# A change to a kernel

A Trainium2 kernel in raw Bass. Each change is traced through the code before it is run; then its result is given, and at the end why.

## The inputs

From the reference program:

~~~python
kernel_name = 'mk_conv_attn_hybrid_d2_conv_nchw256_r2_df0b41'
~~~

The reference program's inputs, by name, type and shape:

~~~text
x: float32 [4, 128, 32, 32]
L0_conv_wK: float32 [128, 128, 1, 1]
L0_conv_wQ: float32 [128, 128, 2, 2]
L0_conv_wV: float32 [128, 128, 2, 2]
L0_conv_q_w: float32 [128, 128]
L0_conv_q_b: float32 [128]
L0_conv_k_w: float32 [64, 128]
L0_conv_k_b: float32 [64]
L0_conv_v_w: float32 [64, 128]
L0_conv_v_b: float32 [64]
L0_conv_ln_g: float32 [128]
L0_conv_ln_b: float32 [128]
L0_conv_o_w: float32 [128, 128]
L0_conv_o_b: float32 [128]
L1_attn_W_q: float32 [128, 64]
L1_attn_W_k: float32 [128, 64]
L1_attn_W_v: float32 [128, 64]
L1_attn_W_o: float32 [64, 128]
L1_attn_b_o: float32 [128]
L1_ffn_router_w: float32 [8, 128]
L1_ffn_w1: float32 [8, 341, 128]
L1_ffn_w2: float32 [8, 128, 341]
L1_ffn_w3: float32 [8, 341, 128]
~~~

## The kernel

This version passes the check below. Parts that the changes do not touch are left out, as marked.

~~~python
from contextlib import ExitStack
import concourse.bass as bass
from concourse import mybir
F32 = mybir.dt.float32
F32R = mybir.dt.float32r
I32 = mybir.dt.int32
ALU = mybir.AluOpType
ACT = mybir.ActivationFunctionType
AX = mybir.AxisListType
P = 128
B, C, HW = 4, 128, 1024
NT = HW // P
HEADS, HD, KEYS = 4, 32, 256
U = 64
E, H = 8, 341
HC = 114
CHUNKS = 3
W_ROWS = ((0, 128), (128, 128), (256, 80), (336, 5))
W_CHUNKS = ((0, 128), (128, 128), (256, 85))
IMG_ROWS = 2 * HW
NB = 8
# ... lines 22 to 26 left out
FIRST_TILE = (0, 3 * 8, FULL_TILES[1], TILES)
assert FIRST_TILE[1] <= FULL_TILES[0]
MAX_TILES = max(b - a for a, b in zip(FIRST_TILE, FIRST_TILE[1:]))
PITCH = B * HW // P + 1
DUMMIES = E
SLOT_TILES = E * PITCH + DUMMIES
ROW = C + 2
# ... lines 34 to 36 left out
GROUP = 4
# ... lines 38 to 42 left out
PRE = "xn - kT0 kT1 qv0 qv1 K Q0 Q1 V"
# ... lines 44 to 52 left out
def overlay(base, *others):
    slots = base + [[] for _ in range(max(at + len(more) for at, more in others) - len(base))]
# ... lines 55 to 70 left out
FIRST = units(PRE, 0)
# ... lines 72 to 77 left out
def flat(slots):
    return [f for slot in slots for f in slot]
# ... lines 80 to 86 left out
def build(nc, a, out):
    ctx = ExitStack()
    with ctx:
# ... lines 90 to 95 left out
        ident = sb("ident", [P, P])
        ones = sb("ones", [P, P])
        spare = sb("spare", [P, 2])
        before = sb("before", [P, P])
        groups = sb("groups", [P, P])
# ... lines 101 to 103 left out
        router_in = sb("router_in", [E, C])
        rows_in = sb("rows_in", [1, 2, P])
        o_b = sb("o_b", [P, 1])
        o_bias = sb("o_bias", [P, 1])
        q_b = sb("q_b", [P, 1])
        k_b = sb("k_b", [P, 1])
        ln_g = sb("ln_g", [P, 1])
        ln_b = sb("ln_b", [P, 1])
        wK_T = sb("wK_T", [P, C])
        wQV_T = sb("wQV_T", [P, 4, 2, C])
        q_wT = sb("q_wT", [P, P])
        k_wT = sb("k_wT", [P, P])
        v_wT = sb("v_wT", [P, P])
        o_wT = sb("o_wT", [P, P])
        o_wTg = sb("o_wTg", [P, P])
        Wq2 = sb("Wq2", [P, P])
        Wk2 = sb("Wk2", [P, P])
        Wv2 = sb("Wv2", [P, P])
        Wo2 = sb("Wo2", [P, C])
        router_T = sb("router_T", [P, P])
        v_b_rows = sb("v_b_rows", [P, P])
        b_o_rows = sb("b_o_rows", [P, P])
        w13_T = sb("w13_T", [P, E, 2 * H])
        w2_T = sb("w2_T", [P, E, CHUNKS * C])
        x = sb("x", [P, B, HW])
        chan = sb("chan", [P, B, 2, 6])
        chan_mv = sb("chan_mv", [P, B, 2])
        grp = sb("grp", [P, B, 2])
# ... lines 132 to 138 stand in the diff
        STACK = 3 * HD
        QS, KH, KL = ([CQ[1 - k][:, i, :] for k in range(2)] for i in range(3))
        late = sb("late", [P, 6 * HW])
        V4 = sb("V4", [P, 2, 2, P])
        Vt = sb("Vt", [P, 2, NT, U])
        shared = sb("shared", [P, 4 * HW])
        probs = shared[:, 0:2 * HW].rearrange("p (i n) -> p i n", i=2)
        probsT = shared[:, 2 * HW:4 * HW].rearrange("p (i n) -> p i n", i=2)
# ... lines 147 to 154 stand in the diff
        tok = [t1[:, b * NT:(b + 1) * NT, :] for b in range(B)]
# ... lines 156 to 164 stand in the diff
        stats = sb("stats", [P, NT, 6])
        mv = sb("mv", [P, NT, 2])
# ... lines 167 to 186 left out
        tile_sum = sb("tile_sum", [P, MAX_TILES])
        tile_at = sb("tile_at", [P, MAX_TILES])
# ... lines 189 to 198 stand in the diff
        res = x[:, :, :].rearrange("p b (i n) -> p (b i) n", i=2)
        assert at <= 6 * HW
        hidT, at = carve(shared, 0, NC, CHUNKS * P)
        act_h, at = carve(shared, at, NC, H)
# ... lines 203 to 205 left out
        slots = nc.dram_tensor("slots", [SLOT_TILES * P, ROW], F32).ap()
        blank = nc.dram_tensor("blank", [DUMMIES * P, ROW], F32).ap()
        q_pass = nc.dram_tensor("q_pass", [B, 2, P, HW], F32).ap()
        k_pass = nc.dram_tensor("k_pass", [B, 2, P, KEYS], F32).ap()
# ... lines 210 to 216 stand in the diff
            r_exp_in r_exp r_cnt_in route_done table index_set pad_in init_z init_done dispatched0 dispatched1 xs_in0
            xs_in1 xs_in2 xs_in3 xs_in4 xs_in5 xs_in6 xs_in7 xsT_pe xsT_act h_pe silu_done hid_ready hT_pe
            hT_dve y_pe ys_ready ys_out0 ys_out1 ys_out2 ys_out3 ys_out4 ys_out5 ys_out6 ys_out7 y12_in0
            y12_in1 y12_in2 y12_in3 sum_step sum_ready fin_pe fin_act out_done0 out_done1 out_done2
            out_done3""".split()
        s = {n: sem(n) for n in names}
# ... lines 223 to 236 stand in the diff
        def tile(i):
            return slice(i * P, (i + 1) * P)
        def wait_if(eng, semaphore, value):
            if not (isinstance(value, int) and value <= 0):
                eng.wait_ge(semaphore, value)
# ... lines 242 to 256 left out
        def normed_of(f):
            if f[0][0] in "ctlo" and f[1] == 2:
                return pixels[:, :].rearrange("p (i c) -> p i c", i=NT)
# ... lines 260 to 267 stand in the diff
                    def slot(i):
                        n = SLOTS_OF_STEP * j + i
                        for f in inner[n] if n < len(inner) else []:
                            fill(*f)
                        if n == SLOTS_OF_STEP * NT - 1:
                            for f in flat(behind):
# ... lines 274 to 279 stand in the diff
        GROUPS = B * NT // 4
        GROUPS_A = 3 * NT // 4
        BODY = 2 * NB
# ... lines 283 to 288 left out
        def schedule(eng, stages, fill, combine):
# ... lines 290 to 311 left out
            for i in range(LOOP_TO, TILES + 2):
                step(i // NB, i % NB, i)
                added = i if eng is nc.vector else i - OUT_LAG
                if added in SUM_AFTER:
                    combine(SUM_AFTER[added])
# ... lines 317 to 335 stand in the diff
                wait_copied(sp, (f"Q{half}", b))
                sp.dma_start(q_pass[b].rearrange("k p t -> p k t")[:, :, r], staged_q[min(b, 1)][:, :, r]).then_inc(s[f"q_put{half}"], 16)
            def put_k(b):
                wait_copied(sp, ("K", b))
                sp.dma_start(k_pass[b].rearrange("k p t -> p k t"), staged_k[min(b, 1)]).then_inc(s["k_put"], 16)
            def stack_q(b, half):
                r = slice(half * 512, (half + 1) * 512)
                sp.wait_ge(s[f"q_put{half}"], 16 * (b + 1))
                for i, k in enumerate((0, 0, 1)):
                    sp.dma_start(CQ[CONV_SET[b]][i * HD:(i + 1) * HD, :, r].bitcast(F32),
                                 folded(q_pass[b, k])[:, :, r]).then_inc(s[f"q_stacked{half}"], 16)
            def stack_k(b):
                sp.wait_ge(s["k_put"], 16 * (b + 1))
# ... lines 349 to 360 stand in the diff
                wait_if(sp, s["sum_ready"], q - NS + 1)
                sp.dma_start(y12[:, q % NS, :, :], y_view[:, 4 * q:4 * q + 4, :]).then_inc(y12_in[q % NS], 16)
            def store(q):
                sp.wait_ge(s["fin_act"], q + 1)
                sp.dma_start(out_r[:, q // 2, (q % 2) * 512:(q % 2) * 512 + 512], res[:, q, :]).then_inc(s[f"out_done{q % NS}"], 16)
            def wait_outputs(n):
                for k in range(NB):
                    sp.wait_ge(ys_out[k], 16 * len(range(k, n, NB)))
            def load(n, q, k):
                wait_if(sp, ys_out[k], q * 16)
                i = bass.ds(n, 1) if not isinstance(n, int) else slice(n, n + 1)
                row = sp.value_load(tile_row[0:1, i], min_val=0, max_val=(SLOT_TILES - 1) * P)
                sp.dma_start(xs[:, k, :], slots[bass.ds(row, P), :]).then_inc(xs_in[k], 16)
# ... lines 374 to 376 left out
            def pad(w):
                row = sp.value_load(pad_row[0:1, w:w + 1], min_val=0, max_val=(SLOT_TILES - 1) * P)
                sp.dma_start(slots[bass.ds(row, P), :], blank[w * P:(w + 1) * P, :]).then_inc(s["pad_in"], 16)
            sp.wait_ge(s["init_done"], 16 * 2)
            sp.wait_ge(s["table"], 1)
            for b in range(2):
                sp.wait_ge(s[f"dispatched{b}"], 16 * 2 * NT)
            loads(0, FIRST_TILE[1])
            sp.wait_ge(s["table"], 2)
            sp.wait_ge(s["dispatched0"], 16 * 4 * NT)
# ... lines 387 to 391 left out
            sp.wait_ge(s["pad_in"], 16 * E)
            sp.wait_ge(s["dispatched1"], 16 * 4 * NT)
# ... lines 394 to 412 left out
                store(q)
            for k in range(NS):
# ... lines 415 to 435 stand in the diff
                           allow_small_or_imprecise_dtypes=True).then_inc(s["const_set"], 1)
            nc.gpsimd.iota(next_row[:, :], pattern=[[PITCH * P, E]], base=0, channel_multiplier=0,
                           allow_small_or_imprecise_dtypes=True).then_inc(s["const_set"], 1)
# ... lines 439 to 452 stand in the diff
                               channel_multiplier=2).then_inc(s["init_z"], 1)
            def dispatch(b, j):
                pool.indirect_dma_start(
                    slots, bass.IndirectOffsetOnAxis(pos_i[:, b % 2, j % 2, j // 2:j // 2 + 1], 0),
# ... lines 457 to 462 left out
            def fill(u, b):
                f = (u, b)
                if f in NORMS:
                    n = NORMS.index(f)
                    pool.wait_ge(s["norm_stats"], n + 1)
                    nc.gpsimd.tensor_scalar(rs_v[:, :], mv[:, :, 1], 1e-5, None, ALU.add).then_inc(s["norm_step"], 1)
                    pool.wait_ge(s["norm_step"], n + 1)
                    nc.gpsimd.tensor_tensor(rs_y[:, :], rs_v[:, :], minus_half[:, :], ALU.pow).then_inc(s["norm_rstd"], 1)
                elif u == "ta1":
                    pool.wait_ge(s["normed_ready"], 2 * norm_of(f) + 2)
                    t = tok[b][:, :, :]
                    nc.gpsimd.tensor_tensor(t, t, normed_of(f), ALU.add).then_inc(s["tok_ready"], 1)
                    pool.wait_ge(s["tok_ready"], 2 * before_it(f, "ta1") + 1)
                    nc.gpsimd.tensor_tensor(t, t, b_o_rows[:, :].unsqueeze(1).broadcast_to((P, NT, C)), ALU.add).then_inc(s["tok_ready"], 1)
                elif u[0] == "x" and u != "xn":
                    j = int(u[1], 16)
                    if j == 0:
                        if b >= 2:
                            pool.wait_ge(s[f"dispatched{b % 2}"], 16 * 2 * NT)
                            for k in range(2):
                                nc.gpsimd.iota(rows[k][:, (b % 2) * NT:(b % 2 + 1) * NT, C:C + 1].bitcast(I32),
                                               pattern=[[2 * P, NT]], base=b * IMG_ROWS + k, channel_multiplier=2).then_inc(s["index_set"], 1)
                            pool.wait_ge(s["index_set"], 2 * (b - 1))
                        pool.wait_ge(s["rows_set"], 2 * (b + 1))
                        pool.wait_ge(s["route_done"], b + 1)
                    dispatch(b, j)
            def step(g, slot):
                pool.wait_ge(s["scores_done"], g + 1)
                slot(0)
# ... lines 492 to 498 stand in the diff
                    fill(*f)
                if n >= ROUTED and n - ROUTED < 2 * NT:
                    fill(f"x{n - ROUTED:x}", 3)
# ... lines 502 to 504 left out
        def _(act):
            kv = lambda w: w.rearrange("(k d) e -> k d e", k=2)
            for k in range(2):
                for src, dst in ((a["L0_conv_k_w"], kw_in), (a["L0_conv_v_w"], vw_in)):
                    for g in range(2):
                        act.dma_start(dst[(2 * k + g) * HD:(2 * k + g + 1) * HD, :], kv(src)[k]).then_inc(s["w_in"], 16)
            col = lambda v: v.rearrange("(p a) -> p a", a=1)
            act.dma_start(q_b[:, :], col(a["L0_conv_q_b"])).then_inc(s["w_in"], 16)
            act.dma_start(o_b[:, :], col(a["L0_conv_o_b"])).then_inc(s["w_in"], 16)
            act.dma_start(ln_g[:, :], col(a["L0_conv_ln_g"])).then_inc(s["w_in"], 16)
            act.dma_start(ln_b[:, :], col(a["L0_conv_ln_b"])).then_inc(s["w_in"], 16)
            for k in range(2):
                for g in range(2):
# ... lines 518 to 534 stand in the diff
                wait_if(act, s["pt_done"], g - 1)
                wait_if(act, s["post_used"], g - 3)
# ... lines 537 to 546 left out
            def probs_copy(g):
                act.wait_ge(s["pt_done"], g + 1)
                wait_if(act, s["pv_done"], g - 1)
                act.activation(probsT[:, g % 2, CUT:HW], S[g % 2][:, CUT:HW], ACT.Copy).then_inc(s["ptB_copied"], 1)
            def out_copy(g):
                act.wait_ge(s["pv_done"], g + 1)
                wait_if(act, s["post_done"], g - 1)
                act.activation(outT[:, g % 2, :], OM[:, 0:P], ACT.Copy).then_inc(s["ot_copied"], 1)
# ... lines 555 to 566 left out
                    exps(g + 1)
            def tail():
# ... lines 569 to 576 stand in the diff
                half = int(u[-1]) if u[-1] in "01" else 0
                r = slice(half * 512, (half + 1) * 512)
                copied = lambda ins: ins.then_inc(s[f"fill_copied{bank_of(f)}"], 1)
                T = TOK_SET[b] if b < B else 0
# ... lines 581 to 595 left out
                elif u in ("Q0", "Q1"):
                    act.activation(staged_q[min(b, 1)][:, 0, r].bitcast(F32R), bank[:, :], ACT.Identity, bias=q_b[:, 0:1]).then_inc(s["hi_done"], 1)
                elif u == "K":
# ... lines 599 to 602 left out
                    act.activation(staged_k[min(b, 1)][:, 0, :].bitcast(F32R), bank[:, 0:KEYS], ACT.Identity, bias=k_b[:, 0:1]).then_inc(s["hi_done"], 1)
# ... lines 604 to 606 left out
                elif u in ("q0", "q1"):
                    act.activation(QS[T][:, r], bank[:, :], ACT.Copy).then_inc(s["hi_done"], 1)
                elif u in ("k0", "k1"):
                    act.activation(KH[T][:, r], bank[:, :], ACT.Copy).then_inc(s["hi_done"], 1)
                elif u in ("v0", "v1"):
# ... lines 612 to 618 stand in the diff
                    for k in range(2):
                        act.activation(rows[k][:, i:i + NT, 0:C], normed_of(f), ACT.Copy).then_inc(s["rows_set"], 1)
# ... lines 621 to 627 stand in the diff
                wait_if(act, s["h_pe"], n - (NC - 1))
                act.activation(xsT[:, k % NC, :], OM[:, 0:P], ACT.Copy).then_inc(s["xsT_act"], 1)
            def silu(n, q, k):
                act.wait_ge(s["h_pe"], n + 1)
                wait_if(act, s["hid_ready"], n - (NC - 1))
                act.activation(act_h[:, k % NC, :], S[k % 2][:, 0:H], ACT.Silu).then_inc(s["silu_done"], 1)
            def gate(n, q, k):
                act.wait_ge(s["y_pe"], n + 1)
                wait_if(act, ys_out[(k - NC) % NB], (q + (k - NC) // NB + 1) * 16)
                act.activation(ys[:, k % NC, :], PO[:, 0:P], ACT.Copy, scale=xs[:, k, C + 1:C + 2]).then_inc(s["ys_ready"], 1)
            def combine(q):
                act.wait_ge(s["fin_pe"], q + 1)
                act.activation(res[:, q, :], sum_bank(q)[:, :], ACT.Copy).then_inc(s["fin_act"], 1)
# ... lines 641 to 644 left out
        def _(dve):
            class Steps:
                def __init__(self, semaphore, base):
                    self.semaphore, self.base, self.n = semaphore, base, 0
                def __call__(self, ins):
                    ins.then_inc(self.semaphore, 1)
                    self.n += 1
                    dve.wait_ge(self.semaphore, self.base + self.n)
            def rsqrt(link, y, v, n, eps):
                h, t = rs_v[:, 0:n], rs_a[:, 0:n]
                link(nc.vector.tensor_scalar(h, v, eps, None, ALU.add))
                link(nc.vector.tensor_scalar(rs_i[:, 0:n], h.bitcast(I32), 1, None, ALU.logical_shift_right))
                link(nc.vector.tensor_scalar(y.bitcast(I32), rs_i[:, 0:n], -1.0, float(MAGIC), ALU.mult, ALU.add))
                for _ in range(NEWTON):
                    link(nc.vector.tensor_tensor(t, y, y, ALU.mult))
# ... lines 660 to 699 stand in the diff
                dve.wait_ge(s["scores_done"], g + 1)
                wait_if(dve, s["exp_done"], g - 1)
                n = HEADS if kind == "conv" else 1
                link(nc.vector.tensor_reduce(rowmax[:, g % 2, 0:n], S[g % 2][:, :].rearrange("p (h k) -> p h k", h=n),
                                             AX.X, ALU.max))
                nc.vector.tensor_scalar(negmax[:, g % 2, 0:n], rowmax[:, g % 2, 0:n],
                                        -(CONV_SCALE if kind == "conv" else TOK_SCALE), None, ALU.mult).then_inc(s["neg_ready"], 1)
            def probs_copy(g):
                dve.wait_ge(s["pt_done"], g + 1)
                wait_if(dve, s["pv_done"], g - 1)
                nc.vector.tensor_copy(probsT[:, g % 2, 0:CUT], S[g % 2][:, 0:CUT]).then_inc(s["ptA_copied"], 1)
            def normalise(g):
# ... lines 712 to 716 left out
                if kind == "conv":
                    nc.vector.tensor_tensor(conv_out[b % 2][:, j, :].rearrange("p (h d) -> p h d", h=HEADS),
                                            post.rearrange("p (h d) -> p h d", h=HEADS),
                                            rowinv[:, g % 4, :].unsqueeze(2).broadcast_to((P, HEADS, HD)),
                                            ALU.mult).then_inc(s["post_used"], 1)
# ... lines 722 to 760 left out
            def fill(u, b):
# ... lines 762 to 817 left out
            def route(part, b):
# ... lines 819 to 832 left out
                if part == "ra":
                    wait_copied(dve, ("g0", b), ("g1", b))
                    first_of(L, "m1", "oh1")
                    V.tensor_tensor(R["ex"][:, :, :], L, wide(r["m1"]), ALU.subtract).then_inc(s["r_exp_in"], 1)
# ... lines 837 to 841 left out
                if part == "rc":
                    src = "a"
                    for n, d in enumerate((1, 2, 4)):
                        dst = ("c1", "c0")[n % 2]
                        V.tensor_copy(R[dst][:, 0:d, :], R[src][:, 0:d, :])
                        step(V.tensor_tensor(R[dst][:, d:NT, :], R[src][:, d:NT, :], R[src][:, 0:NT - d, :], ALU.add))
                        src = dst
                    V.tensor_tensor(R["c0"][:, :, :], R["c1"][:, :, :], R["a"][:, :, :], ALU.subtract).then_inc(s["r_cnt_in"], 1)
                if part == "rd":
# ... lines 851 to 853 left out
                    step(V.tensor_reduce(r["e2"][:, :], R["tmp"][:, :, :], AX.X, ALU.add))
                    step(V.reciprocal(r["p1"][:, :], r["z"][:, :]))
                    step(V.tensor_tensor(r["p2"][:, :], r["e2"][:, :], r["p1"][:, :], ALU.mult))
# ... lines 857 to 863 stand in the diff
                        step(V.tensor_tensor(rows[k][:, (b % 2) * NT:(b % 2 + 1) * NT, C + 1], r[p][:, :], r["z"][:, :], ALU.mult))
                if part == "re":
# ... lines 866 to 879 left out
            def table(part, b):
                step = link
                V = nc.vector
                first, last = FIRST_TILE[b - 1:b + 1]
# ... lines 884 to 903 left out
                if part == "n2":
                    src = run_tiles
                    for m, d in enumerate(spans):
                        V.tensor_copy(cum[m % 2][:, 0:d], src[:, 0:d])
                        step(V.tensor_tensor(cum[m % 2][:, d:G], src[:, d:G], src[:, 0:G - d], ALU.add))
                        src = cum[m % 2]
# ... lines 910 to 921 left out
                if part == "n4":
                    step(V.tensor_reduce(tile_sum[:, 0:n], past, AX.X, ALU.add))
                    step(V.tensor_tensor(at, at, tile_sum[:, 0:n], ALU.add))
                    V.tensor_scalar(tile_row[:, first:last], at, float(P), None, ALU.mult).then_inc(s["table"], 1)
                    if b < 3:
                        step(V.tensor_tensor(below[:, 0:E], upto[:, 0:E], run_tiles[:, 0:E], ALU.subtract))
                        V.tensor_scalar(upto[:, 0:E], upto[:, 0:E], float(n), None, ALU.min)
                        step(V.tensor_scalar(below[:, 0:E], below[:, 0:E], float(n), None, ALU.min))
                        step(V.tensor_tensor(below[:, 0:E], upto[:, 0:E], below[:, 0:E], ALU.subtract))
# ... lines 931 to 937 stand in the diff
                wait_if(dve, s["hT_pe"], n - (NC - 1))
                nc.vector.tensor_tensor(hid[:, k % NC, 0:H], S[k % 2][:, 512:512 + H], act_h[:, k % NC, :], ALU.mult).then_inc(s["hid_ready"], 1)
            def hidden_copy(n, q, k):
                dve.wait_ge(s["hT_pe"], n + 1)
                wait_if(dve, s["y_pe"], n - (NC - 1))
                nc.vector.tensor_copy(hidT[0:HC, k % NC, :], TA[0:HC, 0:CHUNKS * P]).then_inc(s["hT_dve"], 1)
            def combine(q):
                dve.wait_ge(y12_in[q % NS], 16 * (q // NS + 1))
                t = t1[:, 4 * q:4 * q + 4, :]
                nc.vector.tensor_tensor(t, t, y12[:, q % NS, :, 0:C], ALU.add).then_inc(s["sum_step"], 1)
                dve.wait_ge(s["sum_step"], q + 1)
                nc.vector.tensor_tensor(t, t, y12[:, q % NS, :, C:2 * C], ALU.add).then_inc(s["sum_ready"], 1)
            nc.vector.memset(hid[:, :, H:CHUNKS * HC], 0.0).then_inc(s["pad_z"], 1)
            dve.wait_ge(s["pad_z"], 1)
            schedule(dve, (("B", hidden), ("C", hidden_copy)), fill, combine)
            for q in range(GROUPS_A, GROUPS):
                combine(q)
# ... lines 955 to 980 stand in the diff
                wait_if(pe, s["ptB_copied"], g - 1)
# ... lines 982 to 988 left out
                for half in range(2):
                    r = slice(half * 512, (half + 1) * 512)
                    dst = S[g % 2][:, r]
# ... lines 992 to 1051 left out
            def fill(u, b):
# ... lines 1053 to 1055 left out
                n = nth(f)
                half = int(u[-1]) if u[-1] in "01" else 0
# ... lines 1058 to 1063 stand in the diff
                    pe.wait_ge(s["normed_ready"], 2 * norm_of(f) + 1 + half)
                elif u == "rank":
                    pe.wait_ge(s["r_cnt_in"], b + 1)
                elif u in ("wa", "wb"):
                    pe.wait_ge(s["w1_in" if u == "wa" else "w3_in"], 16 * len(W_ROWS))
                elif u == "wc":
                    pe.wait_ge(s["w2stage_in"], 16)
                for k, sources in {"Q": ("kT",), "K": ("qv0", "qv1"), "V": ("qv0", "qv1"), "o": ("c",),
                                   "v": ("l",), "q": ("l",) if u[:2] != "qv" else (), "k": ("l",) if u[:2] != "kT" else (),
                                   "g": ("r",)}.items():
                    if u[0] == k:
                        wait_copied(pe, *((src if src[-1] in "01" else f"{src}{half}", b) for src in sources))
# ... lines 1076 to 1112 left out
                elif u in ("g0", "g1"):
                    for i in range(4):
                        last = mm(bank[:, tile(i)], operandT[:, tile(4 * half + i)], router_T[:, :], start=True, stop=True)
                elif u == "rank":
                    mm(bank[:, 0:NT * E], before[:, :], r8["a"][:, :, :].rearrange("p i e -> p (i e)"), start=True, stop=False)
# ... lines 1118 to 1123 stand in the diff
                wait_if(pe, s["xsT_act"], n)
                tr(OM[:, 0:P], xs[:, k, 0:C], ident[:, :]).then_inc(s["xsT_pe"], 1)
# ... lines 1126 to 1178 left out
~~~

## The check

Each version is built for the chip and then run in the instruction-level simulator with its race detector on. The run must end, and the outputs must be finite and agree with the reference within bounds. A version can fail by a data race, a semaphore race, a deadlock, NaN or inf, wrong values, a read of memory that it has not written, or a refusal by the build. The simulator fills memory that was never written with NaN and refuses most reads of bytes that still belong to an earlier tile.

## Change 1, to the kernel above

~~~diff
--- before.py
+++ after.py
@@ -132,7 +132,6 @@
         dev = sb("dev", [P, B])
         gvar = sb("gvar", [P, 8])
         operandT = sb("operandT", [P, HW])
-        wK_in, qw_in, kw_in, vw_in, ow_in = (operandT[:, k * P:(k + 1) * P] for k in range(5))
         qvT = sb("qvT", [P, 2, 2, C])
         CQ = [sb(f"CQ{k}", [P, HEADS, HW], F32R) for k in range(2)]
         CK = [sb(f"CK{k}", [P, HEADS, KEYS], F32R) for k in range(2)]
@@ -147,8 +146,6 @@
         outT = sb("outT", [P, 2, P])
         piece = lambda i: late[:, i * HW:(i + 1) * HW].rearrange("p (i c) -> p i c", i=NT)
         w1stage = late[:, 3 * HW:3 * HW + CHUNKS * E * C].rearrange("p (c e n) -> p c e n", c=CHUNKS, e=E)
-        staged_q = [t[:, 0:2 * HW].rearrange("p (k t) -> p k t", k=2) for t in (shared, late[:, 3 * HW:6 * HW])]
-        staged_k = [t[:, 2 * HW:2 * HW + 2 * KEYS].rearrange("p (k t) -> p k t", k=2) for t in (shared, late[:, 3 * HW:6 * HW])]
         normed = piece(0)
         conv_out = [piece(1), piece(2)]
         t1 = x[:, :, :].rearrange("p b (i c) -> p (b i) c", c=C)
@@ -156,9 +153,12 @@
         lnb_rep = sb("lnb_rep", [P, P])
         pixels = sb("pixels", [P, HW])
         taps = sb("taps", [P, 4, 256])
-        wQ_in, wV_in = (taps[:, 2 * k:2 * k + 2, :].rearrange("p t n -> p (t n)") for k in range(2))
+        wQ_in, wV_in = (late[:, k * 4 * C:(k + 1) * 4 * C] for k in range(2))
+        wK_in, qw_in, kw_in, vw_in, ow_in = (late[:, HW + k * P:HW + (k + 1) * P] for k in range(5))
         w3stage = sb("w3stage", [P, CHUNKS, E, C])
         rows_both = sb("rows_both", [P, 2 * 2 * NT * ROW])
+        staged_q = [t[:, 0:2 * HW].rearrange("p (k t) -> p k t", k=2) for t in (rows_both, late[:, 3 * HW:6 * HW])]
+        staged_k = [t[:, 2 * HW:2 * HW + 2 * KEYS].rearrange("p (k t) -> p k t", k=2) for t in (rows_both, late[:, 3 * HW:6 * HW])]
         rows = [rows_both[:, k * 2 * NT * ROW:(k + 1) * 2 * NT * ROW].rearrange("p (i c) -> p i c", i=2 * NT) for k in range(2)]
         w2stage = rows_both[:, 0:E * H].rearrange("p (e h) -> p e h", e=E)
         logits = sb("logits", [P, B * NT, E])
@@ -189,10 +189,10 @@
         tile_expert = sb("tile_expert", [P, TILES], I32)
         tile_row = sb("tile_row", [P, TILES], I32)
         pad_row = sb("pad_row", [P, E], I32)
-        empty = w13_T[:, :, :].rearrange("p e h -> p (e h)")[:, 0:2 * DUMMIES * ROW].rearrange("p (k c) -> p k c", c=ROW)
         def carve(base, at, n, width):
             return base[:, at:at + n * width].rearrange("p (i n) -> p i n", i=n), at + n * width
         xs = sb("xs", [P, NB, ROW])
+        assert NB == DUMMIES
         hid, at = carve(late, 0, NC, CHUNKS * HC)
         y12, at = carve(late, at, NS, 4 * 2 * C)
         y12 = y12.rearrange("p i (t n) -> p i t n", t=4)
@@ -210,7 +210,7 @@
         y_rows = nc.dram_tensor("y_rows", [Y_ROWS, C], F32).ap()
         S = [ps(f"S{i}", [P, HW]) for i in range(2)]
         OM, PO, TA, TB = (ps(n, [P, 512]) for n in ("OM", "PO", "TA", "TB"))
-        names = """x_in w_in const_z const_set pad_z wt_done wt_used bias_done bias_used gn_pe gn_dve w1_in w3_in
+        names = """x_in0 x_in wKQV_in w_in const_z const_set pad_z wt_done wt_used bias_done bias_used gn_pe gn_dve gn_read w1_in w3_in
             w2stage_in small_in rows_in dve_pre q_put0 q_put1 k_put q_stacked0 q_stacked1 k_stacked scores_done neg_ready exp_done pt_done ptA_copied ptB_copied
             pv_done ot_copied post_done post_used dve_step fill_done fill_copied0 fill_copied1 xn_ready
             taps_ready hi_done norm_stats norm_step norm_rstd normed_ready tok_ready rows_set
@@ -223,14 +223,15 @@
         xs_in = [s[f"xs_in{k}"] for k in range(NB)]
         ys_out = [s[f"ys_out{k}"] for k in range(NB)]
         y12_in = [s[f"y12_in{k}"] for k in range(NS)]
-        N_W = 22
+        N_W = 19
         SMALL_T = [
-            (wK_in[:, :], wK_T[:, :]),
-            *[(wQ_in[:, tap:C * 4:4], wQV_T[:, tap, 0, :]) for tap in range(4)],
-            *[(wV_in[:, tap:C * 4:4], wQV_T[:, tap, 1, :]) for tap in range(4)],
-            (qw_in[:, :], q_wT[:, :]), (kw_in[:, :], k_wT[:, :]), (vw_in[:, :], v_wT[:, :]), (ow_in[:, :], o_wT[:, :]),
+            [(wK_in[:, :], wK_T[:, :])],
+            [(wQ_in[:, tap:C * 4:4], wQV_T[:, tap, 0, :]) for tap in range(4)],
+            [(wV_in[:, tap:C * 4:4], wQV_T[:, tap, 1, :]) for tap in range(4)],
+            [(qw_in[:, :], q_wT[:, :]), (kw_in[:, :], k_wT[:, :]), (vw_in[:, :], v_wT[:, :]), (ow_in[:, :], o_wT[:, :])],
         ]
-        SMALL_BANK = [OM, PO, TA, TB]
+        SMALL_BANK = [S[0][:, 512:HW], S[1][:, 0:512], S[1][:, 512:HW], OM]
+        GN = ((0, 1), (1, B))
         BANKS = [TA, TB]
         out_r = out.rearrange("b c h w -> c b (h w)")
         block = ctx.enter_context(nc.Block())
@@ -260,8 +261,6 @@
             return {len(NORMS) - 2: taps[:, :, :].rearrange("p t n -> p (t n)").rearrange("p (i c) -> p i c", i=NT),
                     len(NORMS) - 1: pixels[:, :].rearrange("p (i c) -> p i c", i=NT)}.get(norm_of(f), normed)
         def run_phases(step, fill, tail):
-            for f in flat(FIRST):
-                fill(*f)
             for p, (kind, b, inner, behind) in enumerate(PHASES):
                 assert len(inner) <= SLOTS_OF_STEP * NT, (p, len(inner))
                 for j in range(NT):
@@ -274,6 +273,10 @@
                                 fill(*f)
                     step(NT * p + j, slot)
             tail()
+        def first(fill, names):
+            for f in flat(FIRST):
+                if f[0] in names.split():
+                    fill(*f)
         def phase_of(g):
             return PHASES[g // NT][0], PHASES[g // NT][1], g % NT
         OFFSET = {"B": 0, "T": 1, "D": -2, "C": -1}
@@ -317,19 +320,24 @@
         @block.sync
         def _(sp):
             xr = a["x"].rearrange("b c h w -> c b (h w)")
-            for b in range(B):
+            sp.dma_start(x[:, 0, :], xr[:, 0, :]).then_inc(s["x_in0"], 16)
+            sp.dma_start(wK_in[:, :], a["L0_conv_wK"].rearrange("o c h w -> o (c h w)")).then_inc(s["wKQV_in"], 16)
+            sp.dma_start(wQ_in[:, :], a["L0_conv_wQ"].rearrange("o c h w -> o (c h w)")).then_inc(s["wKQV_in"], 16)
+            sp.dma_start(wV_in[:, :], a["L0_conv_wV"].rearrange("o c h w -> o (c h w)")).then_inc(s["wKQV_in"], 16)
+            sp.dma_start(qw_in[:, :], a["L0_conv_q_w"]).then_inc(s["w_in"], 16)
+            for b in range(1, B):
                 sp.dma_start(x[:, b, :], xr[:, b, :]).then_inc(s["x_in"], 16)
-            sp.dma_start(wK_in[:, :], a["L0_conv_wK"].rearrange("o c h w -> o (c h w)")).then_inc(s["w_in"], 16)
-            sp.dma_start(wQ_in[:, :], a["L0_conv_wQ"].rearrange("o c h w -> o (c h w)")).then_inc(s["w_in"], 16)
-            sp.dma_start(wV_in[:, :], a["L0_conv_wV"].rearrange("o c h w -> o (c h w)")).then_inc(s["w_in"], 16)
-            sp.dma_start(qw_in[:, :], a["L0_conv_q_w"]).then_inc(s["w_in"], 16)
             sp.dma_start(ow_in[:, :], a["L0_conv_o_w"]).then_inc(s["w_in"], 16)
-            sp.wait_ge(s["small_in"], 16 * 8)
-            for w, stage, done in (("L1_ffn_w1", w1stage, "w1_in"), ("L1_ffn_w3", w3stage, "w3_in")):
+            sp.dma_start(router_in[:, :], a["L1_ffn_router_w"]).then_inc(s["w_in"], 16)
+            for dst, w in ((Wq2, "L1_attn_W_q"), (Wk2, "L1_attn_W_k"), (Wv2, "L1_attn_W_v")):
+                for k in range(2):
+                    sp.dma_start(dst[:, k * U:(k + 1) * U], a[w]).then_inc(s["small_in"], 16)
+            for k in range(2):
+                sp.dma_start(Wo2[k * U:(k + 1) * U, :], a["L1_attn_W_o"]).then_inc(s["small_in"], 16)
+            def load_up(w, stage, done):
                 for h0, n in W_ROWS:
                     sp.dma_start(stage[h0 % P:h0 % P + n, h0 // P, :, :],
                                  a[w][:, h0:h0 + n, :].rearrange("e h c -> h e c")).then_inc(s[done], 16)
-            sp.dma_start(w2stage[:, :, :], a["L1_ffn_w2"].rearrange("e c h -> c e h")).then_inc(s["w2stage_in"], 16)
             folded = lambda t: t.rearrange("(h d) t -> d h t", h=HEADS)
             def put_q(b, half):
                 r = slice(half * 512, (half + 1) * 512)
@@ -349,12 +357,20 @@
                 for i, k in enumerate((0, 1, 0)):
                     sp.dma_start(CK[CONV_SET[b]][i * HD:(i + 1) * HD, :, :].bitcast(F32),
                                  folded(k_pass[b, k])).then_inc(s["k_stacked"], 16)
+            load_up("L1_ffn_w1", w1stage, "w1_in")
             for b in range(B):
+                if b == 1:
+                    load_up("L1_ffn_w3", w3stage, "w3_in")
+                    sp.dma_start(w2stage[:, :, :], a["L1_ffn_w2"].rearrange("e c h -> c e h")).then_inc(s["w2stage_in"], 16)
+                    sp.wait_ge(s["init_done"], 16 * 2)
                 put_k(b)
                 put_q(b, 0)
                 stack_k(b)
+                if b == 0:
+                    stack_q(b, 0)
                 put_q(b, 1)
-                stack_q(b, 0)
+                if b > 0:
+                    stack_q(b, 0)
                 stack_q(b, 1)
             y_view = y_rows[0:B * IMG_ROWS, :].rearrange("(i p r) c -> p i (r c)", p=P, r=2)
             def load_outputs(q):
@@ -415,21 +431,23 @@
                 sp.wait_ge(s[f"out_done{k}"], 16 * GROUPS // NS)
         @block.gpsimd
         def _(pool):
-            for k, (m, v) in enumerate(((ident, 0.0), (ones, 1.0), (before, 1.0), (groups, 1.0 / GROUP), (router_T, 0.0),
-                                        (w2_T, 0.0), (empty, 0.0))):
-                nc.gpsimd.memset(m if m is empty else m[:], v).then_inc(s["const_z"], 1)
+            for m, v in ((ident, 0.0), (ones, 1.0), (before, 1.0), (groups, 1.0 / GROUP), (router_T, 0.0)):
+                nc.gpsimd.memset(m[:], v).then_inc(s["const_z"], 1)
             nc.gpsimd.memset(minus_half[:], -0.5)
-            pool.wait_ge(s["const_z"], 7)
+            pool.wait_ge(s["const_z"], 5)
             nc.gpsimd.affine_select(out=ident[:, :], in_=ident[:, :], compare_op=ALU.not_equal, fill=1.0, base=0,
                                     pattern=[[-1, P]], channel_multiplier=1).then_inc(s["const_set"], 1)
-            nc.gpsimd.affine_select(out=before[:, :], in_=before[:, :], compare_op=ALU.is_gt, fill=0.0, base=0,
-                                    pattern=[[1, P]], channel_multiplier=-1).then_inc(s["const_set"], 1)
             gv = groups[:, :].rearrange("p (g r) -> p g r", r=GROUP)
             nc.gpsimd.affine_select(out=gv, in_=gv, compare_op=ALU.is_ge, fill=0.0, base=0,
                                     pattern=[[-GROUP, P // GROUP], [0, GROUP]], channel_multiplier=1).then_inc(s["const_z"], 1)
-            pool.wait_ge(s["const_z"], 8)
+            pool.wait_ge(s["const_z"], 6)
             nc.gpsimd.affine_select(out=gv, in_=gv, compare_op=ALU.is_ge, fill=0.0, base=GROUP - 1,
                                     pattern=[[GROUP, P // GROUP], [0, GROUP]], channel_multiplier=-1).then_inc(s["const_set"], 1)
+            nc.gpsimd.affine_select(out=before[:, :], in_=before[:, :], compare_op=ALU.is_gt, fill=0.0, base=0,
+                                    pattern=[[1, P]], channel_multiplier=-1).then_inc(s["const_set"], 1)
+            for m in (w2_T, xs):
+                nc.gpsimd.memset(m[:], 0.0).then_inc(s["const_z"], 1)
+            pool.wait_ge(s["const_z"], 8)
             nc.gpsimd.iota(rev[:, :, :], pattern=[[0, NT], [-1, E]], base=E, channel_multiplier=0,
                            allow_small_or_imprecise_dtypes=True).then_inc(s["const_set"], 1)
             nc.gpsimd.iota(tile_no[:, :], pattern=[[1, MAX_TILES]], base=0, channel_multiplier=0,
@@ -439,14 +457,14 @@
             nc.gpsimd.iota(run_start[:, 0:E], pattern=[[PITCH, E]], base=0, channel_multiplier=0,
                            allow_small_or_imprecise_dtypes=True).then_inc(s["const_set"], 1)
             nc.gpsimd.memset(run_start[:, E:2 * E + 1], float(E * PITCH)).then_inc(s["const_set"], 1)
-            nc.gpsimd.iota(empty[:, :, C:C + 1].bitcast(I32), pattern=[[1, 2 * DUMMIES]], base=B * IMG_ROWS,
-                           channel_multiplier=2 * DUMMIES).then_inc(s["init_z"], 1)
-            pool.wait_ge(s["init_z"], 1)
-            pool.wait_ge(s["small_in"], 16 * 8)
-            pool.dma_start(slots[E * PITCH * P:SLOT_TILES * P, :].rearrange("(p k) c -> p (k c)", k=DUMMIES),
-                           empty[:, 0:DUMMIES, :].rearrange("p k c -> p (k c)")).then_inc(s["init_done"], 16)
-            pool.dma_start(blank.rearrange("(p k) c -> p (k c)", k=DUMMIES),
-                           empty[:, DUMMIES:2 * DUMMIES, :].rearrange("p k c -> p (k c)")).then_inc(s["init_done"], 16)
+            pool.wait_ge(s["w3_in"], 16 * len(W_ROWS))
+            for n, rows_at in enumerate((slots[E * PITCH * P:SLOT_TILES * P, :], blank)):
+                wait_if(pool, s["init_done"], 16 * n)
+                nc.gpsimd.iota(xs[:, :, C:C + 1].bitcast(I32), pattern=[[1, DUMMIES]], base=B * IMG_ROWS + n * DUMMIES * P,
+                               channel_multiplier=DUMMIES).then_inc(s["init_z"], 1)
+                pool.wait_ge(s["init_z"], n + 1)
+                pool.dma_start(rows_at.rearrange("(p k) c -> p (k c)", k=DUMMIES),
+                               xs[:, :, :].rearrange("p k c -> p (k c)")).then_inc(s["init_done"], 16)
             wait_copied(pool, ("wc", E - 2), ("wc", E - 1))
             for k in range(2):
                 nc.gpsimd.iota(rows[k][:, :, C:C + 1].bitcast(I32), pattern=[[2 * P, 2 * NT]], base=k,
@@ -492,7 +510,7 @@
                 slot(1)
                 pool.wait_ge(s["pt_done"], g + 1)
                 slot(2)
-            pool.wait_ge(s["bias_used"], 2)
+            pool.wait_ge(s["bias_used"], 3)
             run_phases(step, fill, lambda: None)
             for n in range(TILES):
                 for f in flat(LAST[n:n + 1]):
@@ -518,17 +536,13 @@
                     h = 2 * k + g
                     act.dma_start(k_b[h * HD:(h + 1) * HD, :],
                                  col(a["L0_conv_k_b"])[k * HD:(k + 1) * HD, :]).then_inc(s["w_in"], 16)
-            act.dma_start(router_in[:, :], a["L1_ffn_router_w"]).then_inc(s["w_in"], 16)
             row = lambda v: v.rearrange("(a n) -> a n", a=1)
             for h in range(HEADS):
                 act.dma_start(rows_in[0:1, 0, h * HD:(h + 1) * HD],
                               row(a["L0_conv_v_b"])[:, (h // 2) * HD:(h // 2 + 1) * HD]).then_inc(s["rows_in"], 16)
             act.dma_start(rows_in[0:1, 1, :], row(a["L1_attn_b_o"])).then_inc(s["rows_in"], 16)
-            for dst, w in ((Wq2, "L1_attn_W_q"), (Wk2, "L1_attn_W_k"), (Wv2, "L1_attn_W_v")):
-                for k in range(2):
-                    act.dma_start(dst[:, k * U:(k + 1) * U], a[w]).then_inc(s["small_in"], 16)
-            for k in range(2):
-                act.dma_start(Wo2[k * U:(k + 1) * U, :], a["L1_attn_W_o"]).then_inc(s["small_in"], 16)
+            act.wait_ge(s["const_z"], 5)
+            act.activation(spare[:, 0:1], ones[:, 0:1], ACT.Copy)
             def exps(g):
                 kind, b, j = phase_of(g)
                 act.wait_ge(s["neg_ready"], g + 1)
@@ -569,8 +583,6 @@
                 out_copy(STEPS - 1)
             def fill(u, b):
                 f = (u, b)
-                if f == ("wa", 0):
-                    act.wait_ge(s["init_done"], 16 * 2)
                 if f in BANKED and u not in ("V", "wc", "g0", "g1", "rank"):
                     act.wait_ge(s["fill_done"], nth(f))
                 bank = BANKS[bank_of(f)] if f in BANKED else None
@@ -612,7 +624,7 @@
                     copied(act.activation(Vt[:, b % 2, 4 * half:4 * half + 4, :],
                                           bank[:, :].rearrange("p (i u) -> p i u", i=4)[:, :, 0:U], ACT.Copy))
                 elif u == "pc":
-                    act.wait_ge(s["init_z"], 3)
+                    act.wait_ge(s["init_z"], 4)
                     act.wait_ge(s["normed_ready"], 2 * norm_of(f) + 2)
                     wait_if(act, s[f"dispatched{b % 2}"], 16 * 2 * NT * (b // 2))
                     i = (b % 2) * NT
@@ -621,7 +633,9 @@
                 elif u == "rb":
                     act.wait_ge(s["r_exp_in"], b + 1)
                     act.activation(r8["ex"][:, :, :], r8["ex"][:, :, :], ACT.Exp).then_inc(s["r_exp"], 1)
+            first(fill, "xn kT0 kT1 qv0 qv1")
             act.wait_ge(s["w_in"], 16 * N_W)
+            first(fill, "K Q0 Q1 V")
             run_phases(step, fill, tail)
             def x_copy(n, q, k):
                 act.wait_ge(s["xsT_pe"], n + 1)
@@ -660,40 +674,34 @@
                     link(nc.vector.scalar_tensor_tensor(out=t, in0=t, scalar=-0.5, in1=h, op0=ALU.mult, op1=ALU.mult))
                     link(nc.vector.scalar_tensor_tensor(out=y, in0=t, scalar=1.5, in1=y, op0=ALU.add, op1=ALU.mult))
             pre = Steps(s["dve_pre"], 0)
-            dve.wait_ge(s["x_in"], 16 * B)
-            for b in range(B):
-                for i in range(2):
-                    last = nc.vector.bn_stats(chan[:, b, i, :], x[:, b, i * 512:(i + 1) * 512])
-            pre(last)
-            for b in range(B):
-                last = nc.vector.bn_aggr(chan_mv[:, b, :], chan[:, b, :, :].rearrange("p i s -> p (i s)"))
-            last.then_inc(s["gn_dve"], 1)
-            dve.wait_ge(s["gn_dve"], 1)
-            dve.wait_ge(s["gn_pe"], 1)
-            pre(nc.vector.tensor_copy(grp[:, :, :].rearrange("p b s -> p (b s)"), S[0][:, 0:2 * B]))
-            pre(nc.vector.tensor_tensor(dev[:, :], chan_mv[:, :, 0], grp[:, :, 0], ALU.subtract))
-            nc.vector.tensor_tensor(dev[:, :], dev[:, :], dev[:, :], ALU.mult).then_inc(s["gn_dve"], 1)
-            dve.wait_ge(s["gn_pe"], 2)
-            pre(nc.vector.tensor_tensor(gvar[:, 0:B], S[0][:, 0:B], grp[:, :, 1], ALU.add))
-            rsqrt(pre, gvar[:, 4:4 + B], gvar[:, 0:B], B, 1e-5)
-            for i, (_, dst) in enumerate(SMALL_T):
-                if i % 4 == 0:
-                    dve.wait_ge(s["wt_done"], i // 4 + 1)
-                last = nc.vector.tensor_copy(dst, SMALL_BANK[i // 4][:, tile(i % 4)])
-                if i % 4 == 3 or i == len(SMALL_T) - 1:
-                    if i == len(SMALL_T) - 1:
-                        dve.wait_ge(s["const_z"], 7)
-                        last = nc.vector.tensor_copy(router_T[:, 0:E], TB[:, P:P + E])
-                    last.then_inc(s["wt_used"], 1)
-            dve.wait_ge(s["wt_used"], 4)
-            nc.vector.tensor_scalar(o_wTg[:, :], o_wT[:, :], ln_g[:, 0:1], None, ALU.mult)
-            dve.wait_ge(s["const_z"], 7)
-            nc.vector.tensor_scalar(lnb_rep[:, :], ones[:, :], ln_b[:, 0:1], None, ALU.mult).then_inc(s["bias_used"], 1)
-            dve.wait_ge(s["bias_done"], 1)
-            nc.vector.tensor_copy(v_b_rows[:, :], OM[:, tile(0)])
-            nc.vector.tensor_tensor(o_bias[:, :], OM[:, P:P + 1], o_b[:, :], ALU.add)
-            nc.vector.tensor_copy(b_o_rows[:, :], OM[:, tile(2)]).then_inc(s["bias_used"], 1)
-            dve.wait_ge(s["bias_used"], 2)
+            def group_stats(b0, b1):
+                dve.wait_ge(s["x_in0"] if b0 == 0 else s["x_in"], 16 * (b1 - b0))
+                for b in range(b0, b1):
+                    for i in range(2):
+                        last = nc.vector.bn_stats(chan[:, b, i, :], x[:, b, i * 512:(i + 1) * 512])
+                pre(last)
+                for b in range(b0, b1):
+                    last = nc.vector.bn_aggr(chan_mv[:, b, :], chan[:, b, :, :].rearrange("p i s -> p (i s)"))
+                last.then_inc(s["gn_dve"], 1)
+            def group_scale(r, b0, b1):
+                n = b1 - b0
+                dve.wait_ge(s["gn_dve"], 2 * r + 1)
+                dve.wait_ge(s["gn_pe"], 2 * r + 1)
+                pre(nc.vector.tensor_copy(grp[:, b0:b1, :].rearrange("p b s -> p (b s)"), S[0][:, 0:2 * n]))
+                pre(nc.vector.tensor_tensor(dev[:, b0:b1], chan_mv[:, b0:b1, 0], grp[:, b0:b1, 0], ALU.subtract))
+                nc.vector.tensor_tensor(dev[:, b0:b1], dev[:, b0:b1], dev[:, b0:b1], ALU.mult).then_inc(s["gn_dve"], 1)
+                dve.wait_ge(s["gn_pe"], 2 * r + 2)
+                nc.vector.tensor_tensor(gvar[:, b0:b1], S[0][:, 0:n], grp[:, b0:b1, 1], ALU.add).then_inc(s["gn_read"], 1)
+                dve.wait_ge(s["gn_read"], r + 1)
+                rsqrt(pre, gvar[:, 4 + b0:4 + b1], gvar[:, b0:b1], n, 1e-5)
+            def weight_copies(i):
+                dve.wait_ge(s["wt_done"], i + 1)
+                for t, (_, dst) in enumerate(SMALL_T[i]):
+                    last = nc.vector.tensor_copy(dst, SMALL_BANK[i][:, tile(t)])
+                if i == len(SMALL_T) - 1:
+                    dve.wait_ge(s["const_z"], 8)
+                    last = nc.vector.tensor_copy(router_T[:, 0:E], PO[:, 3 * P:3 * P + E])
+                last.then_inc(s["wt_used"], 1)
             link = Steps(s["dve_step"], 0)
             def row_max(g):
                 kind, b, j = phase_of(g)
@@ -857,7 +865,7 @@
                     step(V.scalar_tensor_tensor(out=r["s"][:, :], in0=r["p1"][:, :], scalar=1e-9, in1=r["p2"][:, :],
                                                 op0=ALU.add, op1=ALU.add))
                     step(V.reciprocal(r["z"][:, :], r["s"][:, :]))
-                    dve.wait_ge(s["init_z"], 3)
+                    dve.wait_ge(s["init_z"], 4)
                     if b >= 2:
                         dve.wait_ge(s[f"dispatched{b % 2}"], 16 * 2 * NT)
                     for k, p in enumerate(("p1", "p2")):
@@ -931,7 +939,26 @@
                         step(V.tensor_tensor(start, start, below[:, 0:E], ALU.add))
                     if b == 2:
                         last_tiles(run_start[:, E:2 * E], P - 1)
+            group_stats(*GN[0])
+            group_scale(0, *GN[0])
+            weight_copies(0)
+            first(fill, "xn")
+            for i in (1, 2, 3):
+                weight_copies(i)
+            dve.wait_ge(s["wt_used"], 4)
             dve.wait_ge(s["w_in"], 16 * N_W)
+            nc.vector.tensor_scalar(o_wTg[:, :], o_wT[:, :], ln_g[:, 0:1], None, ALU.mult)
+            nc.vector.tensor_scalar(lnb_rep[:, :], ones[:, :], ln_b[:, 0:1], None, ALU.mult).then_inc(s["bias_used"], 1)
+            dve.wait_ge(s["bias_done"], 1)
+            nc.vector.tensor_copy(v_b_rows[:, :], S[0][:, tile(1)]).then_inc(s["bias_used"], 1)
+            dve.wait_ge(s["bias_used"], 2)
+            group_stats(*GN[1])
+            first(fill, "K Q0 Q1 V")
+            group_scale(1, *GN[1])
+            dve.wait_ge(s["bias_done"], 2)
+            nc.vector.tensor_tensor(o_bias[:, :], PO[:, P:P + 1], o_b[:, :], ALU.add)
+            nc.vector.tensor_copy(b_o_rows[:, :], PO[:, tile(2)]).then_inc(s["bias_used"], 1)
+            dve.wait_ge(s["bias_used"], 3)
             run_phases(step, fill, tail)
             def hidden(n, q, k):
                 dve.wait_ge(s["silu_done"], n + 1)
@@ -955,26 +982,19 @@
         @block.tensor
         def _(pe):
             mm, tr = nc.tensor.matmul, nc.tensor.transpose
-            pe.wait_ge(s["const_set"], 5)
-            pe.wait_ge(s["gn_dve"], 1)
-            mm(S[0][:, 0:2 * B], groups[:, :], chan_mv[:, :, :].rearrange("p b s -> p (b s)"), start=True, stop=True).then_inc(s["gn_pe"], 1)
-            pe.wait_ge(s["gn_dve"], 2)
-            mm(S[0][:, 0:B], groups[:, :], dev[:, :], start=True, stop=True).then_inc(s["gn_pe"], 1)
-            pe.wait_ge(s["w_in"], 16 * N_W)
-            for i, (src, _) in enumerate(SMALL_T):
-                last = tr(SMALL_BANK[i // 4][:, tile(i % 4)], src, ident[:, :])
+            def group_sums(r, b0, b1):
+                n = b1 - b0
+                pe.wait_ge(s["gn_dve"], 2 * r + 1)
+                mm(S[0][:, 0:2 * n], groups[:, :], chan_mv[:, b0:b1, :].rearrange("p b s -> p (b s)"), start=True, stop=True).then_inc(s["gn_pe"], 1)
+            def group_spreads(r, b0, b1):
+                pe.wait_ge(s["gn_dve"], 2 * r + 2)
+                mm(S[0][:, 0:b1 - b0], groups[:, :], dev[:, b0:b1], start=True, stop=True).then_inc(s["gn_pe"], 1)
+            def weights_T(i):
+                for t, (src, _) in enumerate(SMALL_T[i]):
+                    last = tr(SMALL_BANK[i][:, tile(t)], src, ident[:, :])
                 if i == len(SMALL_T) - 1:
-                    last = tr(TB[:, P:P + E], router_in[:, :], ident[0:E, 0:E])
-                if i % 4 == 3 or i == len(SMALL_T) - 1:
-                    last.then_inc(s["wt_done"], 1)
-            pe.wait_ge(s["rows_in"], 16 * 5)
-            pe.wait_ge(s["bias_used"], 1)
-            mm(OM[:, tile(0)], ones[0:1, :], rows_in[0:1, 0, :], start=True, stop=True)
-            mm(OM[:, tile(1)], o_wT[:, :], lnb_rep[:, :], start=True, stop=True)
-            mm(OM[:, tile(2)], ones[0:1, :], rows_in[0:1, 1, :], start=True, stop=True).then_inc(s["bias_done"], 1)
-            pe.wait_ge(s["wt_used"], 4)
-            pe.wait_ge(s["small_in"], 16 * 8)
-            pe.wait_ge(s["bias_used"], 2)
+                    last = tr(PO[:, 3 * P:3 * P + E], router_in[:, :], ident[0:E, 0:E])
+                last.then_inc(s["wt_done"], 1)
             def scores(g):
                 kind, b, j = phase_of(g)
                 wait_if(pe, s["ptA_copied"], g - 1)
@@ -1058,6 +1078,8 @@
                 r = slice(half * 512, (half + 1) * 512)
                 if u in ("kT0", "kT1"):
                     pe.wait_ge(s["xn_ready"], b + 1)
+                    if b == 0:
+                        pe.wait_ge(s["wt_used"], 1)
                 elif u in ("qv0", "qv1"):
                     pe.wait_ge(s["taps_ready"], b + 1)
                 elif u in ("c0", "l0", "r0", "c1", "l1", "r1"):
@@ -1118,6 +1140,28 @@
                     mm(bank[:, 0:NT * E], ones[:, :], r8["c0"][:, :, :].rearrange("p i e -> p (i e)"), start=False, stop=True)
                     last = mm(bank[:, P:P + E], ones[:, :], r8["c1"][:, NT - 1, :], start=True, stop=True)
                 last.then_inc(s["fill_done"], 1)
+            pe.wait_ge(s["const_set"], 2)
+            group_sums(0, *GN[0])
+            group_spreads(0, *GN[0])
+            pe.wait_ge(s["wKQV_in"], 16 * 3)
+            for i in (0, 1, 2):
+                weights_T(i)
+            first(fill, "kT0 kT1")
+            pe.wait_ge(s["w_in"], 16 * N_W)
+            weights_T(3)
+            pe.wait_ge(s["rows_in"], 16 * 5)
+            mm(S[0][:, tile(1)], ones[0:1, :], rows_in[0:1, 0, :], start=True, stop=True).then_inc(s["bias_done"], 1)
+            pe.wait_ge(s["wt_used"], 4)
+            first(fill, "qv0 qv1 K Q0 Q1 V")
+            pe.wait_ge(s["bias_used"], 2)
+            group_sums(1, *GN[1])
+            mm(PO[:, tile(1)], o_wT[:, :], lnb_rep[:, :], start=True, stop=True)
+            mm(PO[:, tile(2)], ones[0:1, :], rows_in[0:1, 1, :], start=True, stop=True).then_inc(s["bias_done"], 1)
+            group_spreads(1, *GN[1])
+            pe.wait_ge(s["const_set"], 3)
+            pe.wait_ge(s["small_in"], 16 * 8)
+            pe.wait_ge(s["bias_used"], 3)
+            pe.wait_ge(s["gn_read"], 2)
             run_phases(step, fill, tail)
             def token_T(n, q, k):
                 pe.wait_ge(xs_in[k], q * 16 + 16)
~~~

### Trace

1. Hunks in order.
 - `wK_in … ow_in` leave `operandT`; `wQ_in, wV_in` leave `taps`; all go into `late` columns 0 to 1664. `staged_q[0]`, `staged_k[0]` move from `shared` to `rows_both`. `empty` is dropped and `xs` takes its part.
 - New semaphores `x_in0`, `wKQV_in`, `gn_read`. `N_W` is 19. `SMALL_T` is grouped, on banks S0 upper, S1 lower, S1 upper and OM, with the router in PO.
 - `first()` splits the FIRST fills.
 - SP: loads reordered, w3/w2 loads moved to b==1, an `init_done` wait added.
 - Pool: constants reordered, dummy rows built in `xs` in two passes, `init_z` total now 4, `bias_used` 3.
 - ACT: small loads move to SP, one activation into `spare` is added, the `("wa", 0)` wait is removed.
 - DVE and PE: group norm in two rounds, weight transposes and bias matmuls interleaved with fills.

2. DMA counts. `w_in`: SP issues `qw_in`, `ow_in`, `router_in` = 3. ACT issues 2·2·2 = 8 k/v weights, 4 columns and 4 `k_b` = 16. The total is 19. `wKQV_in` gets 3 and PE waits for 48. `x_in` gets b = 1..3 = 48, and DVE waits `16 * (b1 - b0)` = 48; `x_in0` gets 16 and the wait is 16. `small_in` gets 6 + 2 = 8. Each wait is for the full total, so no partial DMA completion can meet it.

3. Pool counts. Five memsets bring `const_z` to 5, the first select on `groups` makes 6, `w2_T` and `xs` make 8. `const_set`: ident 1, groups 2, before 3. PE waits 2 before using `groups` and `ident`, and 3 before the phases with `rank`. `ones` is covered because Pool passed `const_z` 5 before issuing ident's select. DVE waits 8 before writing `router_T`, and the later `wc` copies into `w2_T` follow that wait.

4. Does DVE read `rev` or `tile_no` unordered, now that PE no longer waits `const_set` 5? Routing follows a token norm. A norm needs `norm_rstd` from Pool, and Pool issues it in `run_phases`, after the iotas and several waits. The Pool instructions come earlier in the same stream, and `rd` also waits `init_z` 4. No gap is visible.

5. Dummy rows. Pass n=0: iota base B·2048, step 8 per partition, 8 entries, giving 1024 distinct indices; `init_z` 1, DMA to the end of `slots`. Pass n=1: `wait_if(pool, s["init_done"], 16)` holds the iota until the first DMA has read `xs`; base is 1024 higher, `init_z` 2, DMA to `blank`. The old range of 2048 indices is covered again. Zero columns come from the `xs` memset behind `const_z` 8. The two `rows` iotas make `init_z` 4, as the changed waits say. SP waits `init_done` 32 before loads overwrite `xs`.

6. The removed ACT wait protected `w13_T`, where `empty` used to be. Nothing is read from there by DMA now. Its side effect was ordering the DRAM write of `slots` before dispatches; SP's `sp.wait_ge(s["init_done"], 16 * 2)` before `put_k(1)` feeds `k_stacked` and so the second conv image. The phase list is left out, so its exact place against the first dispatch is not shown.

7. `rows_both` has 4160 columns. The staging takes 0:2560 and `w2stage` takes 0:2728. Does the w2 DMA overwrite staging that is still being read? In b=0, `stack_k` waits `k_put` 16 and both `stack_q` calls wait `q_put0`, `q_put1` 16. SP issues the w2 DMA only after them, so the put DMAs have read. The writers are behind `wait_copied`. `rows` iotas follow the last `wc` copies.

8. `late`: raw weights lie in 0:1664 and `w1stage` in 3072:6144, so the early w1 load is disjoint. `normed` and `conv_out[0]` overlay the weights. They are written in phases, which depend on PE work after all the transposes. `staged[1]` over `w1stage` keeps its old relation.

9. Group norm round 0. DVE aggr makes `gn_dve` 1; PE writes S0 columns 0:2, `gn_pe` 1; DVE copies with a `pre` wait, then `gn_dve` 2; PE writes S0 column 0, `gn_pe` 2; DVE reads, `gn_read` 1, waits 1. PE meanwhile writes S0 upper, S1 lower and S1 upper, which are other banks. The Trainium skill (PSUM page) forbids two engines on one bank and quadrant at once, so each later write needs a look.

10. `mm(S[0][:, tile(1)], …)` returns to S0's lower bank. Before it PE ran kT0, which waits `xn_ready` 1 and `wt_used` 1, both after DVE's last round 0 read there. Round 1: `group_sums(1)` waits `bias_used` 2, after DVE read `v_b_rows` out of the bank. `group_spreads(1)` waits `gn_dve` 4, after the `grp` copy. Scores into S0 wait `gn_read` 2 and `wt_used` 4. PO: the router columns are read before `wt_used` 4, the bias tiles before `bias_used` 3. The second PO start clears bits, not data.

11. Weight chain: `wt_done` 1..4 pairs with `weight_copies` 0..3. kT needs only `wK_T`, and for b=0 waits `wt_used` 1. qv, K, Q and V follow `wt_used` 4. The last transposes write OM and PO while DVE may read S1, which is disjoint.

12. Can the order deadlock? DVE: copies 0, xn, copies 1 to 3, `bias_used` 1, wait `bias_done` 1, `bias_used` 2, stats 1 (`gn_dve` 3), fills K Q0 Q1 V, scale 1. PE: transposes 0 to 2, kT, transpose 3, `bias_done` 1, wait `wt_used` 4, fills, wait `bias_used` 2, sums. PE's fills need bank copies from ACT and DVE. ACT's kT/qv copies precede its `w_in` wait; DVE's share comes after stats 1, which needs only DMA and `bias_done` 1, already issued. Does DVE owe anything for kT or qv, which it now skips? ACT's line excludes only V, wc, g and rank from its banked waits, which agrees with ACT copying kT/qv. DVE's fill body is left out.

13. SP against Pool: SP at b==1 loads w3, then waits `init_done`. Pool waits `w3_in` 64, then writes the rows. Pool's `wc` wait comes after its init DMAs, and `w2stage_in` is issued before SP's wait. No cycle. Moving `stack_q(0, 0)` before `put_q(0, 1)` needs only `q_put0`.

14. Biases: K and Q copies on ACT follow `w_in`. DVE waits `w_in` before `ln_g`. `v_b_rows` is written and waited on before V. `o_bias` and `b_o_rows` complete at `bias_used` 3, which PE and Pool wait for. ACT's read of `ones` waits `const_z` 5, and `spare` has two columns.

15. Legality: `first` is a local name inside `table`. The 512-column `wQ_in` sliced `tap:512:4` gives 128. One-column fp32 matmuls are ordinary shapes. No buffer grows.

16. Nothing fails on the printed lines. The riskiest new access is the w2 load over `rows_both`, closed by the `q_put`/`k_put` waits in `stack_q` and `stack_k`. Next are the returns to S0's lower bank, closed by `xn_ready` 1 and `wt_used` 1, `bias_used` 2, `gn_dve` 4 and `gn_read` 2. The residual risk sits in fill bodies left out and in the `slots` ordering. The forecast is a pass.

Verdict before the run: it passes the check (chance of passing: 77 in 100).

### Result

The version passed the check. It also gave the right result on a Trainium2 chip.

## Why change 1 passed

A near version failed with a data race:

~~~text
RaceCondition: Single-core race (core 0)
WRITE(shared) without proper synchronization with prior op READ(shared) that updates q_put1 to 16, but this WRITE only waited on q_put1 >= 0. The prior op is SDMA packets on HWDGE queue of SP (qSPDynamicHW) engines 0,1,2,3,4,5,6,7,8,9,10,11,12,13,14,15 (#30 on engine 0).
Prior Instruction I-87 :  SP DMACopy wait:S[fill_copied0]>=4 out=[dt.float32@q_pass_set+512:[[1024, 128], [131072, 2], [1, 512]]] in=[dt.float32@shared_set+512:[[4096, 128], [1024, 2], [1, 512]]] queue=qSPDynamicHW mode=Copy oob_is_err=True cce_op=AluOpType.bypass single_packet=False ant_dge_precooked=True  update:S[q_put1]+=16
[cut]
~~~

From that version to this one:

~~~diff
--- before.py
+++ after.py
@@ -147,6 +147,4 @@
         piece = lambda i: late[:, i * HW:(i + 1) * HW].rearrange("p (i c) -> p i c", i=NT)
         w1stage = late[:, 3 * HW:3 * HW + CHUNKS * E * C].rearrange("p (c e n) -> p c e n", c=CHUNKS, e=E)
-        staged_q = [t[:, 0:2 * HW].rearrange("p (k t) -> p k t", k=2) for t in (shared, late[:, 3 * HW:6 * HW])]
-        staged_k = [t[:, 2 * HW:2 * HW + 2 * KEYS].rearrange("p (k t) -> p k t", k=2) for t in (shared, late[:, 3 * HW:6 * HW])]
         normed = piece(0)
         conv_out = [piece(1), piece(2)]
@@ -160,4 +158,6 @@
         w3stage = sb("w3stage", [P, CHUNKS, E, C])
         rows_both = sb("rows_both", [P, 2 * 2 * NT * ROW])
+        staged_q = [t[:, 0:2 * HW].rearrange("p (k t) -> p k t", k=2) for t in (rows_both, late[:, 3 * HW:6 * HW])]
+        staged_k = [t[:, 2 * HW:2 * HW + 2 * KEYS].rearrange("p (k t) -> p k t", k=2) for t in (rows_both, late[:, 3 * HW:6 * HW])]
         rows = [rows_both[:, k * 2 * NT * ROW:(k + 1) * 2 * NT * ROW].rearrange("p (i c) -> p i c", i=2 * NT) for k in range(2)]
         w2stage = rows_both[:, 0:E * H].rearrange("p (e h) -> p e h", e=E)
~~~

The weak place is the first image's Q staging. `put_q(0, 1)` reads it by DMA, while `stack_q(0, 0)` is now issued earlier and waits only `q_put0`, so scoring of the first half can start with that read still in flight. In the near version the staging lay in `shared`, whose columns 0:2048 are also `probs`. I-87 reads columns 512:1024 and 1536:2048 of `shared` and raises `q_put1` to 16. The racing write knew only `q_put1 >= 0`. The message cuts its name; it is likely a write of the first `exps` into `probs`.

The move of `staged_q` and `staged_k` to `rows_both` removes that overlap. The next printed writer there is the `w2stage` DMA at `b == 1`. SP issues it after `stack_q(0, 1)`, which holds SP with `sp.wait_ge(s[f"q_put{half}"], 16 * (b + 1))`, that is `q_put1` 16; `q_put0` and `k_put` were waited for earlier.

The kernel before the change also staged in `shared`, but there `stack_q(b, 0)` came after `put_q(b, 1)` on the same queue. The Trainium skill's DMA page says that within one queue of one engine a completed later descriptor implies the earlier one has finished reading. That likely protected it; the waits in `scores` are left out. The deciding rule, that a DMA source stays intact until a wait or such order proves it read, comes from the message and that page.

The trace in hindsight. The forecast was right. Step 7 decided it: 4160, 2560 and 2728 columns recount, and `q_put0`, `q_put1` and `k_put` at 16 all precede the w2 load. Step 13 passes the earlier `stack_q(0, 0)` as needing "only `q_put0`", which is true, but does not ask what it once ordered; so the trace misses why staging had to leave `shared` and its overlap with `probs`. Step 6 left the dispatch order of `slots` open, and steps 4, 8 and 12 lean on left-out phase lists or fill bodies; the pass settles these for the simulator, and the chip run gave the right result. No second fault was named.

To carry over. When an SP DMA that releases consumers is moved ahead of another SP DMA still reading a staging buffer, list every overlay of that buffer and check that, before its next compute writer, a wait for the full semaphore count of the read, or of a later DMA on the same queue and engines, proves it read.
